# A change to a kernel

A Trainium2 kernel in raw Bass. Each change is traced through the code before it is run; then its result is given, and at the end why.

## The inputs

From the reference program:

~~~python
kernel_name = 'mk_xattn_ffn_d2_seqx_r8_f9e1e2'
~~~

The reference program's inputs, by name, type and shape:

~~~text
x: float32 [8, 128, 256]
ctx_2048: float32 [8, 128, 256]
L0_xattn_theta_w: float32 [64, 128]
L0_xattn_theta_b: float32 [64]
L0_xattn_phi_w: float32 [64, 128]
L0_xattn_phi_b: float32 [64]
L0_xattn_g_w: float32 [64, 128]
L0_xattn_g_b: float32 [64]
L0_xattn_ln_gamma: float32 [64, 256]
L0_xattn_ln_beta: float32 [64, 256]
L0_xattn_out_w: float32 [128, 64]
L0_xattn_out_b: float32 [128]
L0_ffn_w_gate: float32 [1024, 256]
L0_ffn_w_up: float32 [1024, 256]
L0_ffn_w_down: float32 [256, 1024]
L1_xattn_Wq: float32 [256, 256]
L1_xattn_bq: float32 [256]
L1_xattn_Wkv: float32 [256, 512]
L1_xattn_bkv: float32 [512]
L1_xattn_Wp: float32 [256, 256]
L1_xattn_bp: float32 [256]
L1_ffn_w1: float32 [1024, 256]
L1_ffn_b1: float32 [1024]
L1_ffn_gamma: float32 [1024]
L1_ffn_beta: float32 [1024]
L1_ffn_w2: float32 [256, 1024]
L1_ffn_b2: float32 [256]
~~~

## The kernel

This version passes the check below. Parts that the changes do not touch are left out, as marked.

~~~python
from contextlib import ExitStack
import numpy as np
import concourse.bass as bass
from concourse import mybir
ALU = mybir.AluOpType
ACT = mybir.ActivationFunctionType
AX = mybir.AxisListType
# ... lines 8 to 13 stand in the diff
D = 256
F = 1024
FC = F // P
L = 64
H = 16
HD = D // H
NK = T * P
SLOT = 64
# ... lines 22 to 39 stand in the diff
THPH_BANK = (0, 2, 6, 4)
G_BANK = (1, 3, 7, 5)
K_BANK = (4, 3, 4, 3)
K_TR_BANK = (5, 5, 7, 5, 7, 5, 7, 5)
GATE_BANKS = (4, 5, 0, 1)
UP_BANKS = (6, 7, 2, 3)
ROWS = ["bq", "bk", "bp", "b2"]
WIDE_ROWS = ["b1", "gamma", "beta"]
# ... lines 48 to 55 stand in the diff
        def sb(name, shape, dt=F32):
            return stack.enter_context(nc.sbuf_tensor(name, shape, dt))
        def sem(name):
            return stack.enter_context(nc.semaphore(name))
        xs = sb("xs", [P, T, D])
        cx = sb("cx", [P, T, D])
        xc = sb("xc", [P, T, D])
        x1 = sb("x1", [P, T, D])
        xn = sb("xn", [P, T, D])
        x2, x3 = xc, xs
        attw = sb("attw", [P, 3 * L])
        outw = sb("outw", [P, P])
        gb = sb("gb", [P, 2, D])
# ... lines 69 to 74 stand in the diff
        mhalf = sb("mhalf", [P, T])
        row = sb("row", [P, len(ROWS) * D])
        rowv = {n: row[:, D * i:D * i + D] for i, n in enumerate(ROWS)}
        wqs = sb("wqs", [P, 2, D])
        wkvs = sb("wkvs", [P, 2, 2 * D])
        wps = sb("wps", [P, 2, D])
        stage = sb("stage", [P, 2, 2 * F])
        tern = sb("tern", [P, 5, 2 * F], BF16)
# ... lines 83 to 88 left out
        ve = sb("ve", [P, 4, T])
        rstd = sb("rstd", [P, 4, T])
        small = sb("small", [P, 24, T])
        am, amr, sd, fac, ymx, ycl, yrc, yqs, ydq, nmr = (small[:, i, :] for i in range(10))
        fsum, fneg, fsq, fvar, frs, fnrs = (small[:, i, :] for i in range(10, 16))
        ra = sb("ra", [P, 9 * 1024])
        prob = ra[:, 4096:6144].rearrange("p (b n) -> p b n", b=2)
# ... lines 96 to 102 stand in the diff
        vi = rb[:, 4096:5120].bitcast(I16).rearrange("p (c n) -> p c n", c=2)
        vb = rb[:, 5120:6144].bitcast(BF16).rearrange("p (c n) -> p c n", c=2)
        kb = rb[:, 6144:6656]
        ki = rb[:, 6656:6912].bitcast(I16)
        kh = rb[:, 7168:7680]
        kr1 = rb[:, 7680:8192]
        k3 = [rb[:, 8192 + 1024 * b:9216 + 1024 * b].bitcast(BF16) for b in range(2)]
        thph = rb[:, 10240:12288].rearrange("p (j n) -> p j n", j=NP)
        inter = rb[:, 0:8192].rearrange("p (v c n) -> p v c n", v=2, c=FC)
        mixed = rb[:, 8192:12288].rearrange("p (c n) -> p c n", c=FC)
# ... lines 113 to 120 stand in the diff
        oT = rb[:, 7168:7680].rearrange("p (b c n) -> p b c n", b=2, c=2)
        wide = rb[:, 4096:7168]
        rowv.update({n: wide[:, F * i:F * i + F] for i, n in enumerate(WIDE_ROWS)})
        hw = [ra[:, F * t:F * t + F] for t in range(T)]
        squares = rb[:, 0:512].bitcast(BF16)
        xq4 = stage[:, 0, 0:F].bitcast(BF16).rearrange("p (j n) -> p j n", j=NP)
        xqi = sb("xqi", [P, 2, 2 * D], I16)
# ... lines 128 to 144 left out
        ka = sb("ka", [P, 2 * H])
        ks = sb("ks", [P, 2 * H])
        kr = sb("kr", [P, 2 * H])
        sq = sb("sq", [P, T, H])
        va = sb("va", [P, 3, 2])
        nm = sb("nm", [P, 3])
        eb = sb("eb", [P, 3])
        es = sb("es", [P, 2, H])
        er = sb("er", [P, H])
        ps = stack.enter_context(nc.psum_tensor("ps", [P, 8 * 512], F32))
        def bank(b, n=1):
# ... lines 156 to 161 stand in the diff
                                                    ("ld_att", "ld_const", "ld_row", "ld_kvw", "ld_qpw"))
        ld_wide, ld_ident = sem("ld_wide"), sem("ld_ident")
        ld_w = [sem(f"ld_w{i}") for i in range(5)]
        out_done = sem("out_done")
        const_set = sem("const_set")
        idb_set = sem("idb_set")
        xc_set = sem("xc_set")
        dve_link = sem("dve_link")
        pool_link = sem("pool_link")
        ln_stats, ln_rstd, ln_out = sem("ln_stats"), sem("ln_rstd"), sem("ln_out")
        w_abs, w_tot, w_scale, w_int, w_tern = (sem(n) for n in ("w_abs", "w_tot", "w_scale", "w_int", "w_tern"))
        a_thph, a_g, a_thph_sb, a_g_sb = sem("a_thph"), sem("a_g"), sem("a_thph_sb"), sem("a_g_sb")
        a_sc, a_max, a_exp, a_norm, a_pT, a_pT_act, a_pT_dve = (
            sem(n) for n in ("a_sc", "a_max", "a_exp", "a_norm", "a_pT", "a_pT_act", "a_pT_dve"))
        a_tx, a_tx_sb, a_mom, a_avg, a_var, a_rstd, a_h, a_w, a_x1 = (
            sem(n) for n in ("a_tx", "a_tx_sb", "a_mom", "a_avg", "a_var", "a_rstd", "a_h", "a_w", "a_x1"))
        c_t, c_t_sb, k_ps, k_hat, k_hi, k_three, k_tr, k_tr_sb = (
            sem(n) for n in ("c_t", "c_t_sb", "k_ps", "k_hat", "k_hi", "k_three", "k_tr", "k_tr_sb"))
        k_zero = sem("k_zero")
        v_ps, v_sb, v_q, v_tr, v_tr_sb = (sem(n) for n in ("v_ps", "v_sb", "v_q", "v_tr", "v_tr_sb"))
        tok_max, tok_inv, tok_int, xq_done, xq_tr, xq_tr_sb = (
            sem(n) for n in ("tok_max", "tok_inv", "tok_int", "xq_done", "xq_tr", "xq_tr_sb"))
        d_diag, sb_ps, sb_done = sem("d_diag"), sem("sb_ps"), sem("sb_done")
        gu_ps, g_scaled, g_silu, gu_out, mix_sum, mix_dif = (
            sem(n) for n in ("gu_ps", "g_scaled", "g_silu", "gu_out", "mix_sum", "mix_dif"))
        y_ps, y_scale, y_int, y_bf, y_tr, y_tr_sb, dn_ps, x2_done = (
            sem(n) for n in ("y_ps", "y_scale", "y_int", "y_bf", "y_tr", "y_tr_sb", "dn_ps", "x2_done"))
        q_pad = [sem(f"q_pad{b}") for b in range(2)]
        qz_zero = sem("qz_zero")
# ... lines 191 to 198 stand in the diff
            sem(n) for n in ("f_ps", "f_h", "f_gelu", "f_mean", "f_sq", "f_rstd", "f_norm", "f_gamma", "f_scale",
                             "f_int", "f_bf", "f_tr", "f_tr_sb", "f_dn", "f_out", "x3b"))
        f_sd = sem("f_sd")
        wp_set = sem("wp_set")
        x_d = x.rearrange("b p d -> p b d")
        c_d = ctx_in.rearrange("b p d -> p b d")
        o_d = out.rearrange("b p d -> p b d")
# ... lines 206 to 220 left out
        def _(sp):
# ... lines 222 to 229 left out
            sp.dma_start(wps[:, :, :], wp).then_inc(ld_qpw, 16)
# ... lines 231 to 234 left out
            for t in range(T):
# ... lines 236 to 239 left out
                if t >= 2:
                    sp.wait_ge(s_ps, H * (t - 1))
# ... lines 242 to 249 left out
        def _(pool):
# ... lines 251 to 255 left out
            def rsqrt(src, tmp, dst, n, done):
                link(nc.gpsimd.tensor_scalar(tmp, src, EPS, 1.0, ALU.add, ALU.mult))
# ... lines 258 to 268 left out
            for j in range(NP):
                pool.wait_ge(ld_x[j], 16)
                pool.wait_ge(ld_c[j], 16)
                nc.gpsimd.tensor_tensor(pair(xc, j), pair(xs, j), pair(cx, j), ALU.add).then_inc(xc_set, 1)
# ... lines 273 to 275 left out
            def k_parts(j):
                v = k3[j % 2].rearrange("p (a s d) -> p a s d", s=4, d=HD)
                pool.wait_ge(k_hi, j + 1)
                h3 = kh.rearrange("p (a d) -> p a d", d=HD)
                r3 = kr1.rearrange("p (a d) -> p a d", d=HD)
# ... lines 281 to 283 left out
            for b in range(2):
                v = k3[b].rearrange("p (a s d) -> p a s d", s=4, d=HD)
# ... lines 286 to 308 left out
            nc.gpsimd.memset(rb[:, 0:2048], 0.0).then_inc(qz_zero, 1)
            def x2_bp(j):
                pool.wait_ge(x2_done, 2 * j + 2)
                pool.wait_ge(ld_row, 16)
                nc.gpsimd.tensor_tensor(pair(x1, j), pair(x2, j),
                                        rowv["bp"].unsqueeze(1).to_broadcast([P, 2, D]), ALU.add).then_inc(x2b, 1)
# ... lines 315 to 318 left out
            def x3_b2(t):
                pool.wait_ge(x3_done, t + 1)
                nc.gpsimd.tensor_tensor(x1[:, t, :], x3[:, t, :], rowv["b2"], ALU.add).then_inc(x3b, 1)
            for u in range(U):
                t, h = divmod(u, H)
                pool.wait_ge(s_max, u + 1)
                nc.gpsimd.tensor_scalar(eb[:, u % 3:u % 3 + 1], nm[:, u % 3:u % 3 + 1], sq[:, t, h:h + 1],
                                        LN255, ALU.mult, ALU.add).then_inc(s_bias, 1)
                if u == H:
                    x2_bp(NP - 1)
                if projected_at(u - 3) is not None:
                    x3_b2(projected_at(u - 3))
                tl = projected_at(u - 2)
                if tl is not None and tl % 2 == 1:
                    ln(3, tl // 2)
            def f_minus_mean(t):
                pool.wait_ge(f_gelu, t + 1)
                nc.gpsimd.tensor_scalar(fneg[:, t:t + 1], fsum[:, t:t + 1], -1.0 / F, None, ALU.mult).then_inc(f_mean, 1)
            def f_gammas(t):
                pool.wait_ge(f_norm, t + 1)
                pool.wait_ge(ld_wide, 16)
                nc.gpsimd.tensor_tensor(hw[t], hw[t], rowv["gamma"], ALU.mult).then_inc(f_gamma, 1)
            def f_rstds(t):
                pool.wait_ge(f_sq, t + 1)
                c = slice(t, t + 1)
                link(nc.gpsimd.tensor_scalar(fvar[:, c], fsq[:, c], 1.0 / F, EPS, ALU.mult, ALU.add))
                link(nc.gpsimd.tensor_tensor(frs[:, c], fvar[:, c], mhalf[:, 0:1], ALU.pow))
                nc.gpsimd.tensor_tensor(fnrs[:, c], frs[:, c], fneg[:, c], ALU.mult).then_inc(f_rstd, 1)
# ... lines 347 to 356 left out
        @block.scalar
        def _(act):
            A = nc.scalar.activation
            act.dma_start(idf[:, :], ident).then_inc(ld_ident, 16)
            act.dma_start(col[:, :], cols).then_inc(ld_const, 16)
            act.dma_start(gb[:, :, :], gam_bet).then_inc(ld_const, 16)
            act.dma_start(outw[:, :], out_w).then_inc(ld_const, 16)
# ... lines 364 to 370 stand in the diff
                b = bank(THPH_BANK[j])
                A(thph[:, j, 0:D], b[:, 0:D], ACT.Identity, bias=col[:, 0:1])
                A(thph[:, j, D:2 * D], b[:, D:2 * D], ACT.Identity, bias=col[:, 1:2]).then_inc(a_thph_sb, 1)
            def exps(j):
                act.wait_ge(a_max, j + 1)
                if j >= 2:
                    act.wait_ge(a_pT, j - 1)
                for i in range(4):
                    ins = A(prob[:, j % 2, D * i:D * i + D], bank(PAIR_BANK[j], 2)[:, D * i:D * i + D], ACT.Exp,
                            bias=nmax[:, j, i:i + 1], accum_out=psm[:, j, i:i + 1])
                ins.then_inc(a_exp, 1)
            def pT_out(j):
# ... lines 383 to 385 left out
                A(probT[:, j % 2, 0:512], bank(PAIR_BANK[j]), ACT.Copy).then_inc(a_pT_act, 1)
            def tx_out(j):
                act.wait_ge(a_tx, j + 1)
                A(tx[:, j, :], bank(PAIR_BANK[j])[:, 0:D], ACT.Identity,
                  bias=col[:, 2:3]).then_inc(a_tx_sb, 1)
            def w_sums(i):
                act.wait_ge(ld_w[i], 16)
                A(tern[:, i, :], wslot(i), ACT.Abs, accum_out=wsum[:, i:i + 1]).then_inc(w_abs, 1)
            def w_round(i):
# ... lines 395 to 397 left out
                A(wint[:, :], wslot(i), ACT.Identity, scale=wrec[:, i:i + 1]).then_inc(w_int, 1)
            def ctxT_out(j):
                act.wait_ge(c_t, j + 1)
                A(ctxT[:, :, D * j:D * j + D], bank(4 + j % 2).rearrange("p (c n) -> p c n", c=2),
                  ACT.Copy).then_inc(c_t_sb, 1)
            def k_high(j):
# ... lines 404 to 407 left out
                v = k3[j % 2].rearrange("p (a s d) -> p a s d", s=4, d=HD)
                A(v[:, :, 0, :], kh.rearrange("p (a d) -> p a d", d=HD), ACT.Copy).then_inc(k_hi, 1)
            def kT_out(t):
                act.wait_ge(k_tr, t + 1)
                A(kT[:, :, P * t:P * t + P], bank16(K_TR_BANK[t]).rearrange("p (j n) -> p j n", j=H // 2),
                  ACT.Copy).then_inc(k_tr_sb, 1)
            def vT_out(c):
                act.wait_ge(v_ps, c + 1)
                A(vT[:, c, :], bank(4, 2), ACT.Identity, bias=col[:, 4 + c:5 + c]).then_inc(v_sb, 1)
# ... lines 417 to 455 left out
            def sB_out(j):
                act.wait_ge(sb_ps, j + 1)
                A(sB[:, D * j:D * j + D], bank(j % 2)[:, 0:D], ACT.Identity,
                  scale=wmean[:, GATE:GATE + 1]).then_inc(sb_done, 1)
            def silu(n):
# ... lines 461 to 463 left out
                A(sl[:, n % 2, :], gs[:, n % 2, :], ACT.Silu).then_inc(g_silu, 1)
            def y_round(t):
# ... lines 466 to 468 left out
                A(yi[:, t % 2, :], bank(2 * (t % 2), 2), ACT.Identity, scale=yqs[:, t:t + 1]).then_inc(y_int, 1)
# ... lines 470 to 480 left out
            def n_out(j):
                act.wait_ge(n_tr, j + 1)
                A(xn3T[:, :, D * j:D * j + D], bank(6).rearrange("p (c n) -> p c n", c=2),
                  ACT.Copy).then_inc(n_tr_sb, 1)
            def q_copies(j):
# ... lines 486 to 488 left out
                A(q4[j % 2].rearrange("p (a s d) -> p a s d", s=4, d=HD),
                  ki.rearrange("p (a d) -> p a d", d=HD).unsqueeze(2).to_broadcast([P, 2 * H, 4, HD]),
                  ACT.Copy).then_inc(q_four, 1)
            def yT_out(t):
# ... lines 493 to 495 left out
                A(yT[:, t % 2, :], bank16(4), ACT.Copy).then_inc(y_tr_sb, 1)
            def qT_out(t):
                act.wait_ge(q_tr, t + 1)
                A(qT[:, t, :, :], bank16(6).rearrange("p (j n) -> p j n", j=H // 2),
                  ACT.Copy).then_inc(q_tr_sb, 1)
            def o_out(t):
# ... lines 502 to 530 stand in the diff
                if t < T:
                    y_round(t)
                if t >= 1:
                    yT_out(t - 1)
                if t in N_TR:
                    n_out(N_TR[t])
                if t in Q_TR:
# ... lines 538 to 544 left out
            q_copies(2)
            n_out(3)
            attention(0)
            qT_out(4)
            qT_out(5)
            q_copies(3)
            attention(1)
# ... lines 552 to 557 stand in the diff
                act.wait_ge(f_h, t + 1)
                A(hw[t], hw[t], ACT.Gelu, accum_out=fsum[:, t:t + 1]).then_inc(f_gelu, 1)
            def f_squares(t):
                act.wait_ge(f_mean, t + 1)
                if t >= 1:
                    act.wait_ge(f_sq, t)
                A(squares, hw[t], ACT.Square, bias=fneg[:, t:t + 1], accum_out=fsq[:, t:t + 1]).then_inc(f_sq, 1)
            def f_normalise(t):
                act.wait_ge(f_rstd, t + 1)
                A(hw[t], hw[t], ACT.Identity, bias=fnrs[:, t:t + 1], scale=frs[:, t:t + 1]).then_inc(f_norm, 1)
            def f_round(t):
# ... lines 569 to 571 left out
                A(yi[:, t % 2, :], hw[t], ACT.Identity, scale=yrc[:, t:t + 1]).then_inc(f_int, 1)
# ... lines 573 to 587 left out
        def _(dve):
# ... lines 589 to 601 left out
            def ln_apply(stage_i, j, src):
                dve.wait_ge(ln_rstd, NP * stage_i + j + 1)
                for t in (2 * j, 2 * j + 1):
                    ins = V.tensor_scalar(xn[:, t, :], src[:, t, :], mv[:, stage_i, t, 0:1],
                                          rstd[:, stage_i, t:t + 1], ALU.subtract, ALU.mult)
# ... lines 607 to 614 left out
            def a_normalise(j):
                dve.wait_ge(a_exp, j + 1)
                link(V.reciprocal(prc[:, j, :], psm[:, j, :]))
                for i in range(4):
                    pr = prob[:, j % 2, D * i:D * i + D]
                    ins = V.tensor_scalar(pr, pr, prc[:, j, i:i + 1], None, ALU.mult)
# ... lines 621 to 626 left out
            def a_moments(j):
# ... lines 628 to 631 left out
                V.scalar_tensor_tensor(out=mvt[:, j, 1:2], in0=m, scalar=m, in1=mvt[:, j, 1:2],
                                       op0=ALU.mult, op1=ALU.add).then_inc(a_mom, 1)
            def a_variance(j):
# ... lines 635 to 637 left out
                link(V.tensor_tensor(s[:, 2:3], s[:, 0:1], s[:, 0:1], ALU.mult))
                V.tensor_tensor(s[:, 1:2], s[:, 1:2], s[:, 2:3], ALU.subtract).then_inc(a_var, 1)
            def a_affine(j):
# ... lines 641 to 643 left out
                link(V.scalar_tensor_tensor(out=hh[:, j, :], in0=tx[:, j, :], scalar=s[:, 0:1],
                                            in1=gb[:, 0, :], op0=ALU.subtract, op1=ALU.mult))
                link(V.scalar_tensor_tensor(out=tx[:, j, :], in0=hh[:, j, :], scalar=s[:, 3:4],
                                            in1=gb[:, 1, :], op0=ALU.mult, op1=ALU.add))
                V.tensor_scalar(hh[:, j, :], tx[:, j, :], 0.0, None, ALU.max).then_inc(a_h, 1)
            def a_residual(j):
                dve.wait_ge(a_w, j + 1)
                dve.wait_ge(xc_set, j + 1)
                V.scalar_tensor_tensor(out=pair(x1, j), in0=bank(PAIR_BANK[j], 2).rearrange("p (b n) -> p b n", b=2)[:, :, 0:D],
                                       scalar=col[:, 3:4], in1=pair(xc, j), op0=ALU.add,
                                       op1=ALU.add).then_inc(a_x1, 1)
            def quantise_rows(psum, bias, factor, scale, out_i):
                link(V.tensor_tensor(kb.rearrange("p (b n) -> p b n", b=2), psum.rearrange("p (b n) -> p b n", b=2),
                                     bias.unsqueeze(1).to_broadcast([P, 2, D]), ALU.add))
                kb3 = kb.rearrange("p (a d) -> p a d", d=HD)
                link(V.tensor_reduce(ka[:, :], kb3, AX.X, ALU.max, apply_absolute_value=True))
                link(V.tensor_scalar(scale, ka[:, :], factor / 127.0, QMIN, ALU.mult, ALU.max))
                link(V.reciprocal(kr[:, :], scale))
                if factor != 1.0:
                    link(V.tensor_scalar(kr[:, :], kr[:, :], factor, None, ALU.mult))
                return V.tensor_tensor(out_i.rearrange("p (a d) -> p a d", d=HD), kb3,
                                       kr[:, :].unsqueeze(2).to_broadcast([P, 2 * H, HD]), ALU.mult)
            def k_quant(j):
# ... lines 667 to 671 left out
                V.tensor_tensor(kh.rearrange("p (a d) -> p a d", d=HD), ki.rearrange("p (a d) -> p a d", d=HD),
                                ks[:, :].unsqueeze(2).to_broadcast([P, 2 * H, HD]), ALU.mult).then_inc(k_hat, 1)
            def v_quant(c):
                dve.wait_ge(v_sb, c + 1)
                link(V.tensor_reduce(va[:, 0, c:c + 1], vT[:, c, :], AX.X, ALU.max, apply_absolute_value=True))
                link(V.tensor_scalar(va[:, 1, c:c + 1], va[:, 0, c:c + 1], 1.0 / 127.0, QMIN, ALU.mult, ALU.max))
                link(V.reciprocal(va[:, 2, c:c + 1], va[:, 1, c:c + 1]))
                link(V.tensor_scalar(vi[:, c, :], vT[:, c, :], va[:, 2, c:c + 1], None, ALU.mult))
                V.tensor_scalar(vb[:, c, :], vi[:, c, :], 127.0, -127.0, ALU.min, ALU.max).then_inc(v_q, 1)
            def v_out(c):
                dve.wait_ge(v_tr, c + 1)
                V.tensor_copy(vq[:, :, P * c:P * c + P],
                              bank16(5).rearrange("p (t n) -> p t n", t=T)).then_inc(v_tr_sb, 1)
            def w_scales(i):
                dve.wait_ge(w_tot, i + 1)
                link(V.tensor_scalar(wmean[:, i:i + 1], bank(2)[:, i:i + 1], 1.0 / (D * F), EPS, ALU.mult, ALU.max))
                V.reciprocal(wrec[:, i:i + 1], wmean[:, i:i + 1]).then_inc(w_scale, 1)
            def w_clip(i):
                dve.wait_ge(w_int, i + 1)
                V.tensor_scalar(tern[:, i, :], wint[:, :], 1.0, -1.0, ALU.min, ALU.max).then_inc(w_tern, 1)
# ... lines 692 to 700 left out
            def token_round(j, n, levels):
# ... lines 702 to 704 left out
                for i in range(2):
                    t = 2 * j + i
                    ins = V.tensor_scalar(xqi[:, n % 2, D * i:D * i + D], xn[:, t, :], amr[:, t:t + 1], levels,
                                          ALU.mult, ALU.mult)
# ... lines 709 to 722 left out
            def token_scales(j):
                tj = slice(2 * j, 2 * j + 2)
                V.tensor_scalar(sd[:, tj], am[:, tj], 1.0 / 128.0, None, ALU.mult)
                link(V.tensor_scalar(fac[:, tj], am[:, tj], wmean[:, UP:UP + 1], 1.0 / (128.0 * 32.0), ALU.mult,
                                     ALU.mult))
                if j >= 1:
                    dve.wait_ge(sb_ps, j)
                for i in range(2):
                    ins = V.tensor_scalar(diag[:, i, :], idf[:, :], sd[:, 2 * j + i:2 * j + i + 1], None, ALU.mult)
                ins.then_inc(d_diag, 1)
            def x1_statistics(j):
                dve.wait_ge(a_x1, j + 1)
                ln_statistics(1, j, x1)
            def x1_tokens(j):
                ln_apply(1, j, x1)
# ... lines 738 to 795 left out
            xqT_out(0, 0, bank16(6)[:, 0:512])
# ... lines 797 to 799 left out
            xqT_out(1, 1, bank16(6)[:, 0:512])
# ... lines 801 to 804 left out
            xqT_out(2, 2, bank16(6)[:, 0:512])
# ... lines 806 to 809 left out
            xqT_out(3, 3, bank16(6)[:, 0:512])
            token_scales(3)
            w_scales(3)
            def g_scale(n):
                hf, c = divmod(n, FC)
# ... lines 815 to 818 left out
                V.tensor_tensor(gs[:, n % 2, :], bank(GATE_BANKS[n % 4]), sB[:, 512 * hf:512 * hf + 512],
                                ALU.mult).then_inc(g_scaled, 1)
            def gu_product(n):
                hf, c = divmod(n, FC)
# ... lines 823 to 826 left out
                V.tensor_tensor(inter[:, hf, c, :], bank(UP_BANKS[n % 4]), sl[:, n % 2, :], ALU.mult).then_inc(gu_out, 1)
            def mix(hf, level):
# ... lines 829 to 835 left out
                V.tensor_tensor(dst[:, :, 0], src[:, :, 0], src[:, :, 1], ALU.add).then_inc(mix_sum, 1)
# ... lines 837 to 848 left out
            def y_scales(t):
# ... lines 850 to 852 left out
                link(V.tensor_scalar(ycl[:, c], ymx[:, c], fac[:, c], EPS, ALU.mult, ALU.max))
                V.tensor_scalar(ydq[:, c], ycl[:, c], wmean[:, DOWN:DOWN + 1], 1.0 / 128.0, ALU.mult, ALU.mult)
                link(V.reciprocal(yrc[:, c], ycl[:, c]))
                V.tensor_scalar(yqs[:, c], yrc[:, c], fac[:, c], 128.0, ALU.mult, ALU.mult).then_inc(y_scale, 1)
# ... lines 857 to 861 left out
            def y_residual(t):
                dve.wait_ge(dn_ps, t + 1)
                V.scalar_tensor_tensor(out=x2[:, t, :], in0=bank(5)[:, 0:D], scalar=ydq[:, t:t + 1],
                                       in1=x1[:, t, :], op0=ALU.mult, op1=ALU.add).then_inc(x2_done, 1)
            def q_quant4(j):
                dve.wait_ge(q_ps, j + 1)
                if j >= 1:
                    dve.wait_ge(q_four, j)
                quantise_rows(bank(7), rowv["bq"], 0.25, sq[:, 2 * j:2 * j + 2, :].rearrange("p t h -> p (t h)"),
                              ki).then_inc(q_int, 1)
# ... lines 872 to 878 stand in the diff
                if t >= 1:
                    dve.wait_ge(o_norm, t)
                V.reciprocal(er[:, :], es[:, t % 2, :]).then_inc(o_inv, 1)
            def o_scale(t):
                dve.wait_ge(s_av, H * t + H)
                dve.wait_ge(o_inv, t + 1)
                V.tensor_tensor(osb[:, t, :].rearrange("p (h d) -> p h d", h=H),
                                bank(7)[:, 0:D].rearrange("p (h d) -> p h d", h=H),
                                er[:, :].unsqueeze(2).to_broadcast([P, H, HD]), ALU.mult).then_inc(o_norm, 1)
# ... lines 888 to 895 stand in the diff
                                ALU.mult).then_inc(f_sd, 1)
            def attention(u):
                if u < U:
                    dve.wait_ge(s_ps, u + 1)
                    if u >= 3:
# ... lines 901 to 912 stand in the diff
                    o_sums((u - SUM_LAG) // H - 1)
                if projected_at(u) is not None:
                    o_residual(projected_at(u))
                for step in range(2, 9):
                    tl = projected_at(u - step)
                    if tl is None or tl % 2 == 0:
                        continue
                    j = tl // 2
                    if step == 2:
                        dve.wait_ge(x3_done, tl + 1)
                        ln_statistics(3, j, x3)
                    if step == 4:
                        ln_apply(3, j, x3)
# ... lines 926 to 953 left out
                    scale_wp()
            y_residual(7)
            x2_statistics(3)
            q_quant4(2)
            ln_apply(2, 3, x2)
            attention(0)
# ... lines 960 to 966 stand in the diff
            dve.wait_ge(ld_wide, 16)
            def f_bias(t):
                dve.wait_ge(f_ps, t + 1)
                dve.wait_ge(f_sd, t // 2 + 1)
                V.scalar_tensor_tensor(out=hw[t], in0=bank(WIDE_BANK[t % 2], 2), scalar=sd[:, t:t + 1],
                                       in1=rowv["b1"], op0=ALU.mult, op1=ALU.add).then_inc(f_h, 1)
            def f_scales(t):
                dve.wait_ge(f_gamma, t + 1)
                link(V.tensor_tensor(hw[t], hw[t], rowv["beta"], ALU.add))
# ... lines 976 to 979 left out
                V.tensor_scalar(fac[:, c], ycl[:, c], wmean[:, W2:W2 + 1], 1.0 / 127.0, ALU.mult, ALU.mult)
                V.tensor_scalar(yrc[:, c], nmr[:, c], 127.0, None, ALU.mult).then_inc(f_scale, 1)
# ... lines 982 to 986 left out
            def fT_out(t):
# ... lines 988 to 990 left out
                V.tensor_copy(yT[:, t % 2, :], bank16(t % 2)).then_inc(f_tr_sb, 1)
            def f_residual(t):
                dve.wait_ge(f_dn, t + 1)
                dve.wait_ge(x3b, t + 1)
                V.scalar_tensor_tensor(out=xn[:, t, :], in0=bank(6 + t % 2)[:, 0:D],
                                       scalar=fac[:, t:t + 1], in1=x1[:, t, :], op0=ALU.mult,
                                       op1=ALU.add).then_inc(f_out, 1)
            f_bias(0)
            for t in range(T + 5):
                if 2 <= t < T:
                    f_bias(t)
                if t == 0:
                    f_bias(1)
                    o_scale(T - 1)
                    xqT_out(2, NP + 2, bank16(TOKEN_BANKS[2])[:, 0:512])
                    o_residual(T - 1)
                    dve.wait_ge(x3_done, T)
                    ln_statistics(3, NP - 1, x3)
                if t == 1:
                    ln_apply(3, NP - 1, x3)
                    quantise_tokens(NP - 1, 127.0, 2 * NP - 1)
                    token_scale(NP - 1)
                if t == 3:
                    xqT_out(NP - 1, 2 * NP - 1, bank16(TOKEN_BANKS[NP - 1])[:, 0:512])
# ... lines 1015 to 1023 left out
        def _(pe):
            M = nc.tensor.matmul
            TR = nc.tensor.transpose
            def project(j):
# ... lines 1028 to 1034 left out
                for i in range(2):
                    M(b[L * i:L * i + L, 0:D], attw[:, 0:L], cx[:, 2 * j + i, :], start=True, stop=True)
                for i in range(2):
                    ins = M(b[L * i:L * i + L, D:2 * D], attw[:, L:2 * L], xn[:, 2 * j + i, :], start=True, stop=True)
                ins.then_inc(a_thph, 1)
            def values1(j):
# ... lines 1041 to 1043 left out
                for i in range(2):
                    for s in range(2):
                        o = (2 * i + s) * L
                        ins = M(g[:, o:o + L], xn[:, 2 * j + i, P * s:P * s + P], attw[:, 2 * L:3 * L],
                                start=True, stop=True)
                ins.then_inc(a_g, 1)
            def scores1(j):
# ... lines 1051 to 1055 left out
                for i in range(2):
                    r = slice(L * i, L * i + L)
                    for s in range(2):
                        o = (2 * i + s) * D
                        ins = M(b[:, o:o + D], thph[r, j, P * s:P * s + P], thph[r, j, D:2 * D], start=True, stop=True)
                ins.then_inc(a_sc, 1)
            def prob_transposes(j):
                pe.wait_ge(a_norm, j + 1)
                b = bank(PAIR_BANK[j], 2)
                for i in range(2):
                    for s in range(2):
                        for c in range(2):
                            o = (2 * i + s) * D + P * c
                            ins = TR(b[:, o:o + P], prob[:, j % 2, (2 * i + c) * D + P * s:(2 * i + c) * D + P * s + P],
                                     idf[:, :])
                ins.then_inc(a_pT, 1)
            def attend1(j):
# ... lines 1073 to 1076 left out
                for i in range(2):
                    for s in range(2):
                        ins = M(b[L * i:L * i + L, :], gsb[:, j, (2 * i + s) * L:(2 * i + s) * L + L],
                                probT[:, j % 2, (2 * i + s) * D:(2 * i + s) * D + D], start=(s == 0), stop=(s == 1))
                ins.then_inc(a_tx, 1)
            def average(j):
                pe.wait_ge(a_mom, j + 1)
                pe.wait_ge(ld_const, 80)
                M(bank(PAIR_BANK[j] + 1)[:, 0:2], half_mean[:, :], mvt[:, j, :], start=True,
                  stop=True).then_inc(a_avg, 1)
            def project_out(j):
                pe.wait_ge(a_h, j + 1)
                for i in range(2):
                    r = slice(L * i, L * i + L)
                    ins = M(bank(PAIR_BANK[j] + i)[:, 0:D], outw[r, :], hh[r, j, :], start=True, stop=True)
                ins.then_inc(a_w, 1)
            def token_transposes(j, n, b):
# ... lines 1094 to 1096 left out
                for c in range(2):
                    for i in range(2):
                        ins = TR(b[:, D * c + P * i:D * c + P * i + P], tokens(n)[:, D * i + P * c:D * i + P * c + P],
                                 idb[:, :])
                ins.then_inc(xq_tr, 1)
            def gate_scale(j):
# ... lines 1103 to 1107 left out
                for i in range(2):
                    ins = M(bank(j % 2)[:, P * i:P * i + P], ones[:, :], diag[:, i, :], start=True, stop=True)
                ins.then_inc(sb_ps, 1)
            def ctx_transposes(j):
# ... lines 1112 to 1115 left out
                for c in range(2):
                    for i in range(2):
                        ins = TR(bank(4 + j % 2)[:, D * c + P * i:D * c + P * i + P], cx[:, 2 * j + i, P * c:P * c + P],
                                 idf[:, :])
                ins.then_inc(c_t, 1)
            def v_project(c):
# ... lines 1122 to 1128 left out
                for hf in range(2):
                    for k in range(2):
                        ins = M(bank(4 + hf), wkvs[:, k, D + P * c:D + P * c + P],
                                ctxT[:, k, 512 * hf:512 * hf + 512], start=(k == 0), stop=(k == 1))
                ins.then_inc(v_ps, 1)
            def v_transposes(c):
                pe.wait_ge(v_q, c + 1)
                pe.wait_ge(v_sb, 2)
                pe.wait_ge(idb_set, 1)
                if c == 1:
                    pe.wait_ge(v_tr_sb, 1)
                for t in range(T):
                    ins = TR(bank16(5)[:, P * t:P * t + P], vb[:, c, P * t:P * t + P], idb[:, :])
                ins.then_inc(v_tr, 1)
            def k_project(j):
                if j == 0:
                    pe.wait_ge(v_sb, 2)
                elif j == 1:
# ... lines 1147 to 1149 left out
                for i in range(2):
                    t = 2 * j + i
                    for k in range(2):
                        ins = M(bank(K_BANK[j])[:, D * i:D * i + D], ctxT[:, k, P * t:P * t + P], wkvs[:, k, 0:D],
                                start=(k == 0), stop=(k == 1))
                ins.then_inc(k_ps, 1)
            def head_transposes(t, src, b, ready, freed, freed_at, done):
# ... lines 1157 to 1160 left out
                for jj in range(H // 2):
                    o = (t % 2) * 1024 + jj * P
                    ins = TR(b[:, jj * P:jj * P + P], src[:, o:o + P], idb[:, :])
                ins.then_inc(done, 1)
            def k_transposes(j):
                for t in (2 * j, 2 * j + 1):
# ... lines 1167 to 1170 left out
                    head_transposes(t, k3[j % 2], bank16(K_TR_BANK[t]), k_three, k_tr_sb, t if t < 3 else t - 1, k_tr)
            def w_total(i):
# ... lines 1173 to 1178 left out
                M(bank(2)[:, i:i + 1], ones[:, :], wsum[:, i:i + 1], start=True, stop=True).then_inc(w_tot, 1)
# ... lines 1180 to 1220 left out
            token_transposes(0, 0, bank16(6)[:, 0:512])
            k_project(3)
            average(3)
            token_transposes(1, 1, bank16(6)[:, 0:512])
# ... lines 1225 to 1227 left out
            token_transposes(2, 2, bank16(6)[:, 0:512])
# ... lines 1229 to 1232 left out
            token_transposes(3, 3, bank16(6)[:, 0:512])
            gate_scale(2)
            gate_scale(3)
            def gate_up(n):
                hf, c = divmod(n, FC)
# ... lines 1238 to 1244 left out
                for w, b in ((GATE, GATE_BANKS), (UP, UP_BANKS)):
                    for k in range(2):
                        ins = M(bank(b[n % 4]), tern[:, w, F * k + P * c:F * k + P * c + P],
                                xqT[:, k, 512 * hf:512 * hf + 512], start=(k == 0), stop=(k == 1))
                ins.then_inc(gu_ps, 1)
            def hadamard(t):
# ... lines 1251 to 1256 left out
                for c in range(FC):
                    ins = M(bank(2 * (t % 2), 2)[:, P * c:P * c + P], mixes[hf][:, c, P * (t % 4):P * (t % 4) + P],
                            h128[:, :], start=True, stop=True)
                ins.then_inc(y_ps, 1)
            def wide_transposes(t, ready, freed, ring, b, done):
# ... lines 1262 to 1264 left out
                for c in range(FC):
                    ins = TR(b[:, P * c:P * c + P], yb[:, t % 2, P * c:P * c + P], idb[:, :])
                ins.then_inc(done, 1)
            def down(t, w, ready, freed, ring, b, done):
# ... lines 1269 to 1271 left out
                for c in range(FC):
                    ins = M(b, yT[:, t % 2, P * c:P * c + P], tern[:, w, D * c:D * c + D], start=(c == 0),
# ... lines 1274 to 1289 left out
            def n_transposes(j):
                pe.wait_ge(ln_out, 2 * NP + j + 1)
                bank_6_read()
                for c in range(2):
                    for i in range(2):
                        ins = TR(bank(6)[:, D * c + P * i:D * c + P * i + P], xn[:, 2 * j + i, P * c:P * c + P],
                                 idf[:, :])
                ins.then_inc(n_tr, 1)
                in_bank_6[0] += 1
            def q_project(j):
# ... lines 1300 to 1303 left out
                for i in range(2):
                    t = 2 * j + i
                    for k in range(2):
                        ins = M(bank(7)[:, D * i:D * i + D], xn3T[:, k, P * t:P * t + P], wqs[:, k, :],
                                start=(k == 0), stop=(k == 1))
                ins.then_inc(q_ps, 1)
            def q_transposes(t):
                bank_6_read()
                head_transposes(t, q4[(t // 2) % 2], bank16(6), q_four, None, 0, q_tr)
                in_bank_6[1] += 1
            def scores(u):
                t, h = divmod(u, H)
# ... lines 1316 to 1319 left out
                if u == 2:
                    pe.wait_ge(y_tr_sb, T)
                    pe.wait_ge(x2_done, T)
                if u >= 3:
                    pe.wait_ge(s_exp, u - 2)
                for hf in range(2):
                    ins = M(bank(2 * (u % 3) + hf), qz[t % 2][:, h // 2, h % 2, :], kT[:, h // 2, 512 * hf:512 * hf + 512],
# ... lines 1327 to 1362 stand in the diff
                    pe.wait_ge(f_h, t - 1)
                for hf in range(2):
                    for k in range(2):
                        ins = M(bank(WIDE_BANK[t % 2] + hf), xqT[:, k, P * t:P * t + P],
                                tern[:, W1, F * k + 512 * hf:F * k + 512 * hf + 512], start=(k == 0), stop=(k == 1))
                ins.then_inc(f_ps, 1)
            for t in range(T + 1):
# ... lines 1370 to 1373 left out
                if t >= 1:
                    if t == 1:
                        pe.wait_ge(w_tern, 3)
                    wide_transposes(t - 1, y_bf, y_tr_sb, 1, bank16(4), y_tr)
# ... lines 1378 to 1388 left out
            for u in range(FIRST):
                scores(u)
            n_transposes(3)
            q_project(3)
            q_transposes(4)
            q_transposes(5)
            scores(3)
            q_transposes(6)
            q_transposes(7)
            scores(4)
# ... lines 1399 to 1429 stand in the diff
                if t == 3:
                    token_transposes(NP - 1, 2 * NP - 1, bank16(TOKEN_BANKS[NP - 1])[:, 0:512])
                if 4 <= t < T + 4:
                    wide_transposes(t - 4, f_bf, f_tr_sb, 2, bank16(t % 2), f_tr)
                if t == 5:
                    pe.wait_ge(xq_tr_sb, 2 * NP)
                if t >= 5:
# ... lines 1437 to 1478 left out
~~~

## The check

Each version is built for the chip and then run in the instruction-level simulator with its race detector on. The run must end, and the outputs must be finite and agree with the reference within bounds. A version can fail by a data race, a semaphore race, a deadlock, NaN or inf, wrong values, a read of memory that it has not written, or a refusal by the build. The simulator fills memory that was never written with NaN and refuses most reads of bytes that still belong to an earlier tile.

## Change 1, to the kernel above

~~~diff
--- before.py
+++ after.py
@@ -8,6 +8,8 @@
 F32 = mybir.dt.float32
 BF16 = mybir.dt.bfloat16
 I16 = mybir.dt.int16
+I32 = mybir.dt.int32
+F16 = mybir.dt.float16
 P = 128
 T = 8
 NP = T // 2
@@ -22,18 +24,22 @@
 EPS = 1e-5
 QMIN = 1e-8
 LN255 = float(np.log(255.0))
-TINY = 2.0 ** -100
+FP16_UNIT = 2.0 ** 24
 U = T * H
-RND_LAG = 2
-MOVE_LAG = 3
-TR_LAG = 5
-AV_LAG = 7
-O_LAG = 5
+MOVE_LAG = 1
+TR_LAG = 3
+AV_LAG = 4
+O_LAG = 4
+AV_PAUSE = 4
+RINGS = 6
 N_STAT, N_APPLY, N_TR, Q_PROJ = {3: 0, 5: 1, 7: 2}, {4: 0, 6: 1, 8: 2}, {5: 0, 7: 1}, {6: 0, 8: 1}
 Q_TR = {7: 0, 8: 1}
 FIRST = 3
 SUM_LAG = 3
-PROJ_LAG = 9
+PROJ_LAG = 7
+O_OUT_LAG = 3
+O_TR_LAG = 5
+O_PROJ_LAG = 6
 TOKEN_BANKS = (0, 1, 6, 7)
 WIDE_BANK = (4, 2)
 PAIR_BANK = (0, 2, 6, 0)
@@ -48,8 +54,26 @@
 def projected_at(u):
     t, r = divmod(u - PROJ_LAG, H)
     return t - 1 if r == 0 and 1 <= t < T else None
-def late(u):
-    return projected_at(u + TR_LAG - 1) is not None
+def boundary_at(u, lag):
+    t, r = divmod(u - lag, H)
+    return t - 1 if r == 0 and 1 <= t < T else None
+def by_vector(w):
+    return w % 3 == 2
+def moved_by_vector(w):
+    return sum(by_vector(i) for i in range(w + 1))
+def moved_by_scalar(w):
+    return w + 1 - moved_by_vector(w)
+def attended_at(u):
+    if u >= U:
+        return [u - AV_LAG]
+    last = H + AV_LAG
+    out = []
+    for w in range(max(0, u - last), u):
+        t, h = divmod(w, H)
+        held = t >= 1 and h < 2 * AV_PAUSE
+        if (H * t + AV_LAG + AV_PAUSE + h // 2 if held else w + AV_LAG) == u:
+            out.append(w)
+    return out
 def build(nc, x, ctx_in, att_w, out_w, gam_bet, cols, ident, hada, blk, rows, wide_rows, w_gate, w_up, w_down,
           wq, wkv, wp, w1, w2, out):
     with ExitStack() as stack:
@@ -69,6 +93,7 @@
         col = sb("col", [P, 6])
         idf = sb("idf", [P, P])
         idb = sb("idb", [P, P], BF16)
+        idh = sb("idh", [P, P], F16)
         h128 = sb("h128", [P, P])
         half_mean = sb("half_mean", [P, P])
         ones = sb("ones", [P, P])
@@ -96,7 +121,7 @@
         probT = ra[:, 6144:8192].rearrange("p (b n) -> p b n", b=2)
         kT = ra[:, 0:4096].bitcast(BF16).rearrange("p (j n) -> p j n", j=H // 2)
         qT = ra[:, 4096:8192].bitcast(BF16).rearrange("p (t j n) -> p t j n", t=T, j=H // 2)
-        vq = ra[:, 8192:9216].bitcast(BF16).rearrange("p (t n) -> p t n", t=T)
+        vq = ra[:, 8192:9216].bitcast(F16).rearrange("p (t n) -> p t n", t=T)
         rb = sb("rb", [P, 12 * 1024])
         ctxT = rb[:, 0:2048].rearrange("p (c n) -> p c n", c=2)
         vT = rb[:, 2048:4096].rearrange("p (c n) -> p c n", c=2)
@@ -113,8 +138,7 @@
         mixes = [ra[:, 4096:8192].rearrange("p (c n) -> p c n", c=FC), mixed]
         xn3T = rb[:, 2048:4096].rearrange("p (c n) -> p c n", c=2)
         esc = [rb[:, 8192 + 512 * b:8704 + 512 * b].bitcast(I16) for b in range(3)]
-        rq = [rb[:, b:b + 512].bitcast(BF16) for b in (9728, 10240, 7680)]
-        rT = [rb[:, 10752 + 512 * b:11264 + 512 * b].bitcast(BF16) for b in range(3)]
+        rT = [tern[:, b // 2, 1024 * (b % 2):1024 * (b % 2) + 1024].bitcast(F16) for b in range(RINGS)]
         q4 = [rb[:, 4096 + 1024 * b:5120 + 1024 * b].bitcast(BF16) for b in range(2)]
         qz = [rb[:, 1024 * b:1024 * b + 1024].bitcast(BF16).rearrange("p (j e n) -> p j e n", e=2, n=P) for b in range(2)]
         osb = rb[:, 2048:4096].rearrange("p (t n) -> p t n", t=T)
@@ -156,6 +180,8 @@
             return ps[:, b * 512:(b + n) * 512]
         def bank16(b):
             return bank(b).bitcast(BF16)
+        def half_bank(b):
+            return bank(b).bitcast(F16)
         ld_x = [sem(f"ld_x{j}") for j in range(NP)]
         ld_c = [sem(f"ld_c{j}") for j in range(NP)]
         ld_att, ld_const, ld_row, ld_kvw, ld_qpw = (sem(n) for n in
@@ -191,8 +217,8 @@
         n_tr, n_tr_sb, q_ps, q_four, q_tr, q_tr_sb = (
             sem(n) for n in ("n_tr", "n_tr_sb", "q_ps", "q_four", "q_tr", "q_tr_sb"))
         q_int = sem("q_int")
-        s_ps, s_max, s_bias, s_exp, s_round, s_tr, s_tr_sb, s_av = (
-            sem(n) for n in ("s_ps", "s_max", "s_bias", "s_exp", "s_round", "s_tr", "s_tr_sb", "s_av"))
+        s_ps, s_max, s_bias, s_exp, s_tr, s_moved_act, s_moved_dve, s_av = (
+            sem(n) for n in ("s_ps", "s_max", "s_bias", "s_exp", "s_tr", "s_moved_act", "s_moved_dve", "s_av"))
         o_inv, o_norm, o_tr, o_tr_sb, p_ps, x3_done, x2b = (
             sem(n) for n in ("o_inv", "o_norm", "o_tr", "o_tr_sb", "p_ps", "x3_done", "x2b"))
         f_ps, f_h, f_gelu, f_mean, f_sq, f_rstd, f_norm, f_gamma, f_scale, f_int, f_bf, f_tr, f_tr_sb, f_dn, f_out, x3b = (
@@ -364,7 +390,8 @@
             act.dma_start(half_mean[:, :], blk).then_inc(ld_const, 16)
             act.dma_start(h128[:, :], hada).then_inc(ld_const, 16)
             act.wait_ge(ld_ident, 16)
-            nc.scalar.activation(idb[:, :], idf[:, :], ACT.Copy).then_inc(idb_set, 1)
+            nc.scalar.activation(idb[:, :], idf[:, :], ACT.Copy)
+            nc.scalar.activation(idh[:, :], idf[:, :], ACT.Copy).then_inc(idb_set, 1)
             def thph_out(j):
                 act.wait_ge(a_thph, j + 1)
                 act.wait_ge(ld_const, 80)
@@ -502,29 +529,27 @@
                 act.wait_ge(o_tr, t + 1)
                 if t >= 2:
                     act.wait_ge(p_ps, t - 1)
-                A(oT[:, t % 2, :, :], bank(7 if t == T - 1 else 6)[:, 0:D].rearrange("p (c n) -> p c n", c=2),
+                A(oT[:, t % 2, :, :], bank(7)[:, D:2 * D].rearrange("p (c n) -> p c n", c=2),
                   ACT.Copy).then_inc(o_tr_sb, 1)
             def move(w):
                 act.wait_ge(s_tr, w + 1)
-                if w >= 3:
-                    act.wait_ge(s_av, w - 2)
-                A(rT[w % 3].bitcast(F32), bank(6), ACT.Copy).then_inc(s_tr_sb, 1)
+                if w >= RINGS:
+                    act.wait_ge(s_av, w - RINGS + 1)
+                A(rT[w % RINGS].bitcast(I32), bank(6).bitcast(I32), ACT.Copy).then_inc(s_moved_act, 1)
             def attention(u):
                 if u < U:
                     t, h = divmod(u, H)
                     act.wait_ge(s_bias, u + 1)
                     if u >= 3:
-                        act.wait_ge(s_round, u - 2)
+                        act.wait_ge(s_tr, u - 2)
                     if h == 0 and t >= 2:
                         act.wait_ge(o_norm, t - 1)
                     A(esc[u % 3], bank(2 * (u % 3), 2), ACT.Exp, bias=eb[:, u % 3:u % 3 + 1], scale=sq[:, t, h:h + 1],
                       accum_out=es[:, t % 2, h:h + 1]).then_inc(s_exp, 1)
-                if late(u - MOVE_LAG - 1):
-                    move(u - MOVE_LAG - 1)
                 w = u - MOVE_LAG
-                if 0 <= w < U and not late(w):
+                if u >= FIRST and w < U and not by_vector(w):
                     move(w)
-                tp = projected_at(w + TR_LAG)
+                tp = boundary_at(u, O_OUT_LAG)
                 if tp is not None:
                     o_out(tp)
             for t in range(T + 1):
@@ -552,6 +577,8 @@
             qT_out(6)
             attention(2)
             qT_out(7)
+            move(0)
+            move(1)
             for u in range(FIRST, U + MOVE_LAG):
                 attention(u)
             def gelu(t):
@@ -872,7 +899,7 @@
             def scale_wp():
                 dve.wait_ge(ld_qpw, 32)
                 for k in range(2):
-                    ins = V.tensor_scalar(wps[:, k, :], wps[:, k, :], va[:, 1, k:k + 1], None, ALU.mult)
+                    ins = V.tensor_scalar(wps[:, k, :], wps[:, k, :], va[:, 1, k:k + 1], FP16_UNIT, ALU.mult, ALU.mult)
                 ins.then_inc(wp_set, 1)
             def o_sums(t):
                 dve.wait_ge(s_exp, H * t + H)
@@ -888,8 +915,12 @@
             def o_residual(t):
                 dve.wait_ge(p_ps, t + 1)
                 dve.wait_ge(x2b, t // 2 + 1)
-                V.tensor_tensor(x3[:, t, :], bank(7 if t == T - 1 else 6)[:, 0:D], x1[:, t, :],
-                                ALU.add).then_inc(x3_done, 1)
+                V.tensor_tensor(x3[:, t, :], bank(7)[:, D:2 * D], x1[:, t, :], ALU.add).then_inc(x3_done, 1)
+            def move(w):
+                dve.wait_ge(s_tr, w + 1)
+                if w >= RINGS:
+                    dve.wait_ge(s_av, w - RINGS + 1)
+                V.tensor_copy(rT[w % RINGS].bitcast(F32), bank(6)).then_inc(s_moved_dve, 1)
             def token_scale(j):
                 tj = slice(2 * j, 2 * j + 2)
                 V.tensor_scalar(sd[:, tj], am[:, tj], wmean[:, W1:W1 + 1], 1.0 / 127.0, ALU.mult,
@@ -901,12 +932,9 @@
                         dve.wait_ge(s_bias, u - 2)
                     V.tensor_reduce(nm[:, u % 3:u % 3 + 1], bank(2 * (u % 3), 2), AX.X, ALU.max,
                                     negate=True).then_inc(s_max, 1)
-                w = u - RND_LAG
-                if 0 <= w < U:
-                    dve.wait_ge(s_exp, w + 1)
-                    if w >= 3:
-                        dve.wait_ge(s_tr, w - 2)
-                    V.tensor_scalar(rq[w % 3], esc[w % 3], 255.0, TINY, ALU.min, ALU.max).then_inc(s_round, 1)
+                w = u - TR_LAG
+                if 0 <= w < U and by_vector(w):
+                    move(w)
                 if u >= H + O_LAG and (u - O_LAG) % H == 0:
                     o_scale((u - O_LAG) // H - 1)
                 if u >= H + SUM_LAG and (u - SUM_LAG) % H == 0:
@@ -960,7 +988,7 @@
             attention(1)
             q_quant4(3)
             attention(2)
-            for u in range(FIRST, U + O_LAG - 1):
+            for u in range(FIRST, U + O_LAG):
                 attention(u)
             for j in (0, 1):
                 xqT_out(j, NP + j, bank16(TOKEN_BANKS[j])[:, 0:512])
@@ -1327,36 +1355,37 @@
                             start=True, stop=True)
                 ins.then_inc(s_ps, 1)
             def moved(u):
-                pe.wait_ge(s_tr_sb, u + 1)
+                if by_vector(u):
+                    pe.wait_ge(s_moved_dve, moved_by_vector(u))
+                else:
+                    pe.wait_ge(s_moved_act, moved_by_scalar(u))
             def round_transposes(u):
-                pe.wait_ge(s_round, u + 1)
-                if projected_at(u + TR_LAG - 1) is not None:
-                    pe.wait_ge(x3_done, projected_at(u + TR_LAG - 1) + 1)
-                elif u >= 1:
+                pe.wait_ge(s_exp, u + 1)
+                if u >= 1:
                     moved(u - 1)
                 for c in range(T):
-                    ins = TR(bank16(6)[:, P * c:P * c + P], rq[u % 3][:, P * c:P * c + P], idb[:, :])
+                    ins = TR(half_bank(6)[:, P * c:P * c + P], esc[u % 3].bitcast(F16)[:, P * c:P * c + P], idh[:, :])
                 ins.then_inc(s_tr, 1)
             def attend(u):
                 t, h = divmod(u, H)
                 moved(u)
                 if h == 0 and t >= 1:
-                    pe.wait_ge(o_norm, t)
+                    pe.wait_ge(x3_done, t)
                 for c in range(T):
-                    ins = M(bank(7)[:, HD * h:HD * h + HD], rT[u % 3][:, P * c:P * c + P],
+                    ins = M(bank(7)[:, HD * h:HD * h + HD], rT[u % RINGS][:, P * c:P * c + P],
                             vq[:, c, HD * h:HD * h + HD], start=(c == 0), stop=(c == T - 1))
                 ins.then_inc(s_av, 1)
             def o_transposes(t):
                 pe.wait_ge(o_norm, t + 1)
                 for c in range(2):
-                    ins = TR(bank(7 if t == T - 1 else 6)[:, P * c:P * c + P], osb[:, t, P * c:P * c + P], idf[:, :])
+                    ins = TR(bank(7)[:, D + P * c:D + P * c + P], osb[:, t, P * c:P * c + P], idf[:, :])
                 ins.then_inc(o_tr, 1)
-            def o_project(t):
-                pe.wait_ge(o_tr_sb, t + 1)
-                for k in range(2):
-                    ins = M(bank(7 if t == T - 1 else 6)[:, 0:D], oT[:, t % 2, k, :], wps[:, k, :], start=(k == 0),
-                            stop=(k == 1))
-                ins.then_inc(p_ps, 1)
+            def o_project(t, k):
+                if k == 0:
+                    pe.wait_ge(o_tr_sb, t + 1)
+                ins = M(bank(7)[:, D:2 * D], oT[:, t % 2, k, :], wps[:, k, :], start=(k == 0), stop=(k == 1))
+                if k == 1:
+                    ins.then_inc(p_ps, 1)
             def widen(t):
                 pe.wait_ge(xq_tr_sb, NP + t // 2 + 1)
                 if t >= 2:
@@ -1399,31 +1428,35 @@
             pe.wait_ge(q_tr_sb, T)
             pe.wait_ge(q_four, NP)
             pe.wait_ge(wp_set, 1)
-            for u in range(TR_LAG, U + AV_LAG):
+            round_transposes(0)
+            round_transposes(1)
+            attend(0)
+            for u in range(TR_LAG + 2, U + AV_LAG):
                 if u < U:
                     scores(u)
-                if projected_at(u - 1) is not None:
-                    o_project(projected_at(u - 1))
-                if 0 <= u - TR_LAG < U:
+                if u - TR_LAG < U:
                     round_transposes(u - TR_LAG)
-                if 0 <= u - AV_LAG < U:
-                    attend(u - AV_LAG)
-                if projected_at(u) is not None:
-                    moved(u - TR_LAG)
-                    o_transposes(projected_at(u))
+                for w in attended_at(u):
+                    attend(w)
+                if boundary_at(u, O_TR_LAG) is not None:
+                    o_transposes(boundary_at(u, O_TR_LAG))
+                for k in range(2):
+                    if boundary_at(u, O_PROJ_LAG + k) is not None:
+                        o_project(boundary_at(u, O_PROJ_LAG + k), k)
                 if u == U + 1:
                     pe.wait_ge(s_exp, U - 1)
                     for j in (0, 1):
                         token_transposes(j, NP + j, bank16(TOKEN_BANKS[j])[:, 0:512])
-                if u == U + 3:
+                if u == U + 2:
                     pe.wait_ge(w_tern, 5)
                     widen(0)
-                if u == U + 4:
+                if u == U + 3:
                     pe.wait_ge(s_exp, U)
                     widen(1)
             token_transposes(2, NP + 2, bank16(TOKEN_BANKS[2])[:, 0:512])
             o_transposes(T - 1)
-            o_project(T - 1)
+            o_project(T - 1, 0)
+            o_project(T - 1, 1)
             for t in range(2, T + 5):
                 if t < T:
                     widen(t)
~~~

### Trace

**Step 1. The hunks, in order.**
- Dtype names I32 and F16.
- TINY becomes FP16_UNIT = 2^24. Lags become MOVE 1, TR 3, AV 4, O 4, PROJ 7. AV_PAUSE 4, RINGS 6 and O_OUT/O_TR/O_PROJ lags 3/5/6 are new.
- `late` goes. `boundary_at`, `by_vector`, the move counters and `attended_at` come.
- `idh` is added. `vq` is viewed as F16. `rq` goes. `rT` becomes six fp16 rings in `tern` slots 0 to 2.
- `s_round` and `s_tr_sb` become `s_moved_act` and `s_moved_dve`.
- ScalarE: idh copy, o_out reads bank 7 columns D:2D, int32 moves from bank 6, exp waits `s_tr`.
- VectorE: `scale_wp` times 2^24, o_residual on bank 7 D:2D, fp32 moves, no rounding pass.
- TensorE: fp16 transposes straight from `esc`, attends on six rings, o_project split in two, new main loop and tail.

**Step 2. Number format.** Exp writes int16 values 0..255 to `esc`. Read as F16, n is the subnormal n·2^-24. The old pass clipped at 255. The peak is exp(ln 255), and a spline error of a few hundred ULP does not reach 255.5. The transpose writes fp16 to bank 6, its input dtype uncast. `vq` holds integers up to 127, exact in fp16. `scale_wp` multiplies by 2^24, which restores the scale after normalisation.

**Step 3. Does the ScalarE int32 copy lose bits?** The Trainium skill's ScalarE page gives fp32 internal compute. A packed pair is at most 255·65536+255 = 16,711,935, below 2^24 = 16,777,216, so conversion both ways is exact. For VectorE, `rT[...].bitcast(F32), bank(6)` carries patterns up to 0x00FF00FF: small normals or subnormals, never NaN. The skill does not say outright that a VectorE fp32 copy keeps subnormals, nor how TensorE treats fp16 ones. No printed line shows a flush. This remains a residual risk.

**Step 4. Space and first write of rT.** Ring b takes 1024 two-byte elements of `tern[:, b // 2]`, so b = 0..5 fills slots 0, 1 and 2. `w_tern` ≥ 3 gates down and ≥ 5 gates widen, consistent with gate, up, down in 0..2 and W1, W2 in 3, 4; the constants are not printed. The first move waits `s_tr` 1. Its transpose follows every gate_up and down matmul on TensorE, where matmuls complete in program order. Old weights are therefore read before being overwritten. idh costs 256 bytes.

**Step 5. esc reuse and bank 6.** exp(u) overwrites the slot of u-3 after `s_tr` ≥ u-2, which is round_transposes(u-3). round_transposes(u) waits `moved(u - 1)`, so bank 6 has been read. Index 0 follows `q_tr_sb` ≥ T. move(w+1) needs `s_tr` w+2, itself behind moved(w), so the two movers never share bank 6.

**Step 6. Counts.** ScalarE moves 0, 1 explicitly, then w = u-1 from u = 3: 2 is skipped, 3, 4, ... up to 127 at u = 128. VectorE moves 2 at u = 5, and so on to 125 at u = 128. For w = 4, moved_by_vector is 1 and moved_by_scalar is 4: ScalarE moved 0, 1, 3, 4. Each semaphore has one incrementing engine.

**Step 7. attended_at.** u = 5 gives w = 1, after the explicit attend(0). For tile t ≥ 1: h = 0, 1 at 16t+8; 2, 3 at +9; 4, 5 at +10; 6, 7 at +11; h = 8 at +12; h = 15 at +19. u = 128..131 gives 124..127. Every w appears once and in order. Transposes run 0, 1, then 2 at u = 5 to 127 at u = 130.

**Step 8. Does an attend break the split o_project?** `start=True` clears written-bits over the whole bank, so an attend between k = 0 and k = 1 would turn the second add into an overwrite. k = 0 is at 16t+6 and k = 1 at 16t+7. The previous tile's last attend is at 16t+3 and the next at 16t+8; o_transposes is at 16t+5. Between the two halves TensorE writes only score banks and bank 6. The partial sum survives.

**Step 9. Bank 7 conflicts.** o_scale reads 0:D before `o_norm`, and o_transposes waits for it. o_out reads D:2D, and o_project waits `o_tr_sb`. o_residual reads, and attend with h = 0 waits `x3_done` ≥ t. The first attend follows `q_four` ≥ NP, after q_quant4's reads. Each handover of bank 7 has its wait.

**Step 10. Rings in the pause.** move(w) needs `s_av` ≥ w-5. At TensorE trip 16t+9, moved(16t+5) needs 16t, reached at trip 16t+3. Trip 16t+10 needs moved(16t+6), hence 16t+1; trip 16t+8 brought 16t+2. No cycle arises from ring depth.

**Step 11. Boundary deadlock.** ScalarE at 16t+3 does exp, move(16t+2) if its own, then o_out, which blocks until TensorE trip 16t+5. That trip needs `s_exp` 16t+3 for both scores and transpose, and moved(16t+1): all already done. o_transposes needs `o_norm` t from VectorE trip 16t+4, which waits on `s_ps` 16t+5, possibly move(16t+1), and `s_av` 16t: TensorE trips up to 16t+4. Trip 16t+6 needs exp(16t+3), issued before o_out. At 16t+7 o_residual needs k = 1 of that same trip, and `x2b` comes from GpSimd's x2_bp. The chain advances.

**Step 12. Start and tail.** move(0) waits for round_transposes(0), behind `q_tr_sb` 8 (qT_out(7) comes earlier on ScalarE) and `wp_set`, issued earlier on VectorE. At U+1, banks 0 and 1 are free after `s_exp` 127. At U+2 widen(0) takes banks 4 and 5, whose last exp was 125, already awaited. At U+3 widen(1) takes 2 and 3 after `s_exp` 128. VectorE ends at u = 131 with o_sums(7), then runs xqT_out(0), which widen(0) awaits; its last move needs transpose 125.

**Step 13. idb and idh.** The idb copy carries no increment; the idh copy behind it does. ScalarE is strict FIFO, and thph_out uses the same pair form, though FIFO alone is not stated to be a completion rule. With strict FIFO, the increment on the idh copy likely covers the idb copy ahead of it.

**Step 14. Weighing.** No certain fault was met. The riskiest new access is the accumulating o_project in bank 7 beside attends, closed by `H * t + AV_LAG + AV_PAUSE + h // 2`. Subnormal handling and unprinted aliases of `tern` are the remaining risks. The forecast is that this version passes.

Verdict before the run: it passes the check (chance of passing: 84 in 100).

### Result

The version passed the check. It also gave the right result on a Trainium2 chip.

## Why change 1 passed

A near version deadlocked:

~~~text
DeadlockException: Deadlock detected!
simulate(): machine quiescent with 24 timeline(s) still parked — deadlock:
  core 0 I-106: parked on SemWait { wait: SyncWait { sync_type: semaphore, id: 230, ant_name: Some("f_out"), wait_mode: sem_ge_imm, wait_value: Some(1), wait_reg: None }, receive_overhead_ns: 0 }
  core 0 I-1565: parked on SemWait { wait: SyncWait { sync_type: semaphore, id: 211, ant_name: Some("o_tr"), wait_mode: sem_ge_imm, wait_value: Some(8), wait_reg: None }, receive_overhead_ns: 4 }
[cut]
~~~

From that version to this one:

~~~diff
--- before.py
+++ after.py
@@ -1448,8 +1448,8 @@
                     for j in (0, 1):
                         token_transposes(j, NP + j, bank16(TOKEN_BANKS[j])[:, 0:512])
-                if u == U + 3:
+                if u == U + 2:
                     pe.wait_ge(w_tern, 5)
                     widen(0)
-                if u == U + 4:
+                if u == U + 3:
                     pe.wait_ge(s_exp, U)
                     widen(1)
~~~

The change most easily breaks at the end of the TensorE loop. `AV_LAG` drops from 7 to 4, so `for u in range(TR_LAG + 2, U + AV_LAG)` runs u = 5 to 131 (U = 128). The last trip is U + 3. This version places `widen(1)` under `if u == U + 3:`, in that final trip.

The near version has `if u == U + 4:`. That is 132, which the loop never reaches, so `widen(1)` is never issued. Only `widen(0)` raises `f_ps`. On VectorE, `f_bias(1)` waits for `f_ps` 2 and stands before `o_scale(T - 1)`. TensorE goes on to `o_transposes(T - 1)`, which waits for `o_norm` 8, an increment only that `o_scale` gives. `widen(2)`, the next `f_ps` increment, lies behind it on TensorE. The cycle is closed.

The message names waits for `o_tr` ≥ 8 and `f_out` ≥ 1. These are the downstream victims: `o_tr` 8 comes from the blocked `o_transposes(7)`, and `f_out` from the final stage. The VectorE and TensorE waits fall in the cut part, so that pair is read from the printed code, not from the message. The earlier kernel had `U + 4` with `AV_LAG` = 7, so its loop reached 134.

The deciding rule comes from the code: an awaited increment under a guard in the loop is issued only if the guard's trip lies inside the loop's range.

The trace in hindsight. The forecast was right. Step 12 decided it: it places `widen(0)` at U+2 and `widen(1)` at U+3 and checks their banks and waits. It did not state that U+3 is the last trip for this guard, nor that `f_bias(1)` precedes `o_scale(7)` on VectorE, which is the place the near version broke.

One clause of step 11 is stated without its ground: at ScalarE's `o_out` it calls moved(16t+1) "already done". Where `by_vector(16t+1)` holds (t = 1, 4, 7), VectorE makes that move in its trip 16t+4, as the same step says in its next sentence. That trip needs nothing ScalarE issues after `o_out`, so the conclusion stands. 

Step 4 guessed the `tern` slot constants, which are not printed. Step 3 left open whether subnormals survive TensorE and the VectorE copy; the correct result on a chip settles this for this kernel's use. Step 13's pairing of two ScalarE copies under one increment showed no fault in the runs; that proves no completion rule.

To carry over. When a lag that sets a software-pipelined loop's end is shortened, recompute the last trip and check that each `if u == U + k` guard still fires, then follow the semaphore its body raises to the engines that wait on it.
